# A change to a kernel

A Trainium2 kernel in raw Bass. Each change is traced through the code before it is run; then its result is given, and at the end why.

## The inputs

From the reference program:

~~~python
kernel_name = 'mk_conv_attn_hybrid_d2_conv_nchw256_r2_608108'
~~~

The reference program's inputs, by name, type and shape:

~~~text
x: float32 [8, 128, 32, 32]
L0_conv_wq: float32 [16, 128]
L0_conv_bq: float32 [16]
L0_conv_wk: float32 [16, 128]
L0_conv_bk: float32 [16]
L0_conv_wv: float32 [128, 128]
L0_conv_bv: float32 [128]
L1_attn_g_in_w: float32 [384, 128]
L1_attn_g_in_b: float32 [384]
L1_attn_g_out_w: float32 [128, 128]
L1_attn_g_out_b: float32 [128]
L1_attn_t_in_w: float32 [384, 128]
L1_attn_t_in_b: float32 [384]
L1_attn_t_out_w: float32 [128, 128]
L1_attn_t_out_b: float32 [128]
L1_attn_fus_w1: float32 [256, 256]
L1_attn_fus_b1: float32 [256]
L1_attn_fus_w2: float32 [128, 256]
L1_attn_fus_b2: float32 [128]
L1_attn_ffn_w1: float32 [256, 128]
L1_attn_ffn_b1: float32 [256]
L1_attn_ffn_w2: float32 [128, 256]
L1_attn_ffn_b2: float32 [128]
L1_attn_gn_g: float32 [128]
L1_attn_gn_b: float32 [128]
L1_attn_fn_g: float32 [128]
L1_attn_fn_b: float32 [128]
L1_ffn_gate_w: float32 [128, 8]
L1_ffn_gate_b: float32 [8]
L1_ffn_w1: float32 [8, 128, 512]
L1_ffn_b1: float32 [8, 512]
L1_ffn_w2: float32 [8, 512, 128]
L1_ffn_b2: float32 [8, 128]
~~~

## The kernel

This version passes the check below. Parts that the changes do not touch are left out, as marked.

~~~python
from contextlib import ExitStack
import numpy as np
import concourse.bass as bass
from concourse import mybir
F32 = mybir.dt.float32
BF16 = mybir.dt.bfloat16
U32 = mybir.dt.uint32
ALU = mybir.AluOpType
ACT = mybir.ActivationFunctionType
AX = mybir.AxisListType
P = 128
B = 8
N = 1024
C = 128
NT = N // P
HT = NT // 2
HN = N // 2
D = 16
HEADS = C // D
# ... lines 20 to 32 left out
KROWS = TERMS * D
# ... lines 34 to 37 left out
CAP = (5 * B * N) // (4 * E)
CT = CAP // P
FF = 512
FC = FF // P
# ... lines 42 to 46 left out
ONEHOT_STEP = 6
ROUTE_STEPS = 23
NORM_STEPS = 5
# ... lines 50 to 76 stand in the diff
    [("o_tokens", q, h) for q in range(QUADS) for h in range(2)]
    + [("o_channels", w, h) for w in range(2) for h in range(2)]
    + [u for h in range(2) for u in [("fuse1", 0, h), ("fuse1", 1, h), ("fuse2", h)]]
# ... lines 80 to 82 left out
TAIL_TURN = {u: n for n, u in enumerate(TAIL_USES)}
TAIL_COUNT = (B - 1) * (len(TAIL_USES) + 2) + 2
# ... lines 85 to 87 left out
END_TURN = {u: n for n, u in enumerate(END_USES)}
# ... lines 89 to 91 left out
PARTS = {
    "score_tile": [("pe", 0.22, 0.22), ("act", 0.54, 0.1)],
    "pv_group": [("pe", 1.0, 0.25)],
    "weights": [("sp", 3.0, 15.0), ("pe", 8.0, 0.2), ("dve", 8.0, 0.2), ("act", 0.1, 0.2)],
# ... lines 96 to 99 left out
    "load_x": [("sp", 0.4, 9.0)],
    "x_tokens": [("pe", 0.5, 0.3), ("act", 0.55, 0.1)],
    "conv_qk": [("pe", 0.9, 0.3), ("act", 1.25, 0.1)],
    "split": [("dve", 1.3, 0.2), ("act", 1.0, 0.2)],
    "split_low0": [("dve", 1.3, 0.2), ("sp", 0.4, 4.5)],
    "split_low": [("dve", 1.3, 0.2), ("sp", 1.3, 4.5)],
    "conv_stacks": [("sp", 5.5, 2.5)],
    "conv_v": [("pe", 0.87, 0.3), ("dve", 0.6, 0.1)],
    "conv_max": [("pe", 0.22, 0.22), ("dve", 0.6, 0.1)],
    "conv_guard": [("dve", 1.2, 0.1), ("pe", 0.1, 0.3), ("act", 0.3, 0.2), ("sp", 2.1, 2.5)],
    "conv_exp": [("pe", 0.22, 0.22), ("act", 0.54, 0.1)],
    "conv_pv": [("pe", 1.85, 0.25), ("dve", 0.5, 0.1)],
    "a_channels": [("pe", 0.45, 0.3), ("act", 0.54, 0.1)],
# ... lines 113 to 120 stand in the diff
    "recall": [("sp", 0.9, 8.5)],
    "bias": [("pool", 4.9, 0.2)],
    "local_dot": [("sp", 0.9, 6.0), ("pool", 3.6, 0.2)],
# ... lines 124 to 165 left out
EARLIER = {"head": 0.0, "maxima": 5.0, "scores": 0.0, "tail": 0.0, "local": 1.0}
# ... lines 167 to 173 left out
class Steps:
    def __init__(self):
        self.steps = []
        self.found = {}
        self.uses = {}
        self.keep_from = None
        self.keeps_on = False
    def add(self, chain, ahead, step, *before, banks=None, at=0.0):
        n = len(self.steps)
        deps = [(self.found[x], None) for x in before if x in self.found]
        held = None
        if banks:
            name, count = banks
            uses = self.uses.setdefault(name, [])
            if len(uses) >= count:
                held = uses[-count]
# ... lines 190 to 195 stand in the diff
        for n, (chain, ahead, step, deps, held, from_) in enumerate(self.steps):
            for k, (engine, time, arrives) in enumerate(PARTS[step[0]]):
                b = set()
                if k:
                    b.add(len(parts) - 1)
# ... lines 201 to 206 left out
                last_in[chain, engine] = len(parts)
                if engine == "pe":
                    part_of[n, "read"] = len(parts) + (1 if k + 1 < len(PARTS[step[0]]) else 0)
                part_of[n, "end"] = len(parts)
                parts.append((engine, time + BESIDES[engine], arrives, (ahead, step)))
                early.append(EARLIER.get(chain, 0.0))
                ready.append(from_)
                before.append(b)
        way = [0.0] * len(parts)
        for k in reversed(range(len(parts))):
            way[k] += parts[k][1] + parts[k][2]
            for b in before[k]:
                way[b] = max(way[b], way[k])
        done, free, orders = {}, {}, {}
        opens, left = [[] for _ in parts], [len(b) for b in before]
        for k, b in enumerate(before):
            for x in b:
                opens[x].append(k)
        todo = [k for k in range(len(parts)) if not left[k]]
        while todo:
            at = {}
            for k in todo:
                at[k] = max([free.get(parts[k][0], 0.0), ready[k]] + [done[b] for b in before[k]])
            first = min(at.values())
            k = min((k for k in at if at[k] <= first + TOGETHER), key=lambda k: (-way[k] - early[k], k))
            engine, time, arrives, step = parts[k]
            gap = at[k] - free.get(engine, 0.0)
            if engine == "pe" and self.keeps_on and step[1][0].startswith("end_") and gap > KEEP_OVER:
                orders[engine].append((step[0], ("end_keep_on", int(gap * KEEP_SHARE / KEEP_TAKES))))
# ... lines 236 to 238 left out
            orders.setdefault(engine, []).append(step)
            todo.remove(k)
            for x in opens[k]:
                left[x] -= 1
                if not left[x]:
                    todo.append(x)
# ... lines 245 to 265 stand in the diff
    s.add("head", a, ("stats_t", h), (a, ("conv_pv", HT * h + HT - 1)))
    s.add("head", a, ("norm_t", h), (a, ("stats_t", h)), (a - 1, ("keep",)))
def conv_half(s, a, h, ps=HEAD_PS):
    for j in range(NT):
        conv_exp(s, a, h, j, ps, (a, ("conv_pv", HT - 1)))
    for i in range(HT * h, HT * h + HT):
        conv_pv(s, a, i, ps)
    conv_norm(s, a, h)
def first_conv(s, a, ps):
    for use in FIRST_CONV:
        if use[0] == "conv_exp":
            conv_exp(s, a, use[1], use[2], ps)
        else:
            conv_pv(s, a, use[1], ps)
            if use[1] % HT == HT - 1:
                conv_norm(s, a, use[1] // HT)
def head_b(s, a, ps=HEAD_PS):
    s.add("head", a, ("keep",), (a, ("norm_t", 1)))
    for h in range(2):
# ... lines 285 to 295 stand in the diff
              (a, ("query_stacks", quad, t // (TILES // 2))), banks=MAX_PS)
    s.add("maxima", a, ("guard", quad), (a, ("max_tile", quad, TILES - 1)), banks=MAX_PS)
    s.add("maxima", a, ("guard_rows", quad), (a, ("guard", quad)),
          (a, ("guard_rows", 0)) if quad else (a - 1, ("guard_rows", 1)))
def scores(s, a, quad):
# ... lines 301 to 307 left out
    for n in range(TILES):
        s.add("scores", a, ("score_tile", quad, n), (a, ("guard_rows", quad)), (a, ("pv_group", quad, n // QH - 2)),
              banks=SCORE_PS)
# ... lines 311 to 313 left out
def local_attention(s, a):
    for g in range(NT // 2):
        s.add("local", a, ("local_dot", g), (a, ("local_out", g - 1)) if g else (a - 1, ("local_out", NT // 2 - 1)),
              (a, ("local_qkv", NT - 2)), (a, ("local_qkv", NT - 1)))
# ... lines 318 to 320 left out
def tail_a(s, a):
    for q in range(QUADS):
        for h in range(2):
            s.add("tail", a, ("o_tokens", q, h), (a, ("o_copy", q, h)), banks=TAIL_PS)
    s.add("tail", a, ("recall",), (a, ("keep",)), (a - 1, ("store_t2",)))
    for w in range(2):
        for h in range(2):
            s.add("tail", a, ("o_channels", w, h), (a, ("o_tokens", 1, 1)),
                  *([(a, ("local_out", NT // 2 - 1))] if w else []), banks=TAIL_PS)
# ... lines 330 to 365 left out
def values(s, a):
    for h in range(2):
        s.add("tail", a, ("global_v", h), (a, ("a_channels", 1)), (a - 1, ("pv_group", 1, GROUPS - 1)), banks=TAIL_PS)
def end_of_half(s, a, h):
    chain, ps = f"end{h}", (f"end{h}", 2)
    def add(name, *args, ps=None, before=()):
        s.add(chain, a, ("end_" + name, h, *args), *before, banks=ps)
# ... lines 373 to 399 left out
def all_steps():
    s = Steps()
    s.add("x", 0, ("load_x",))
    s.add("x", 0, ("weights",))
    head_a(s, 0, EARLY_PS)
    s.add("x", 1, ("load_x",), (0, ("conv_v", 1)))
    first_conv(s, 0, EARLY_PS)
    head_b(s, 0, EARLY_PS)
    stacks(s, 0, 0)
    stacks(s, 0, 1)
    values(s, 0)
    head_a(s, 1, EARLY_PS)
    conv_half(s, 1, 0, EARLY_PS)
    maxima(s, 0, 0)
    for a in range(B):
        if a + 2 < B:
            s.add("x", a + 2, ("load_x",), (a + 1, ("conv_v", 1)))
        if a:
            tail_a(s, a - 1)
            tail_b(s, a - 1)
        local_attention(s, a)
        maxima(s, a, 1)
        if a + 1 < B:
            conv_half(s, a + 1, 1)
            head_b(s, a + 1)
        scores(s, a, 0)
        scores(s, a, 1)
        if a + 1 < B:
            stacks(s, a + 1, 0)
            maxima(s, a + 1, 0)
            stacks(s, a + 1, 1)
            values(s, a + 1)
        if a + 2 < B:
            head_a(s, a + 2)
            conv_half(s, a + 2, 0)
    s.add("tail", B - 1, ("recall",), (B - 1, ("keep",)), (B - 2, ("store_t2",)))
    s.add("tail", B - 1, ("bias",), (B - 1, ("recall",)))
# ... lines 437 to 443 stand in the diff
    x_b = x.rearrange("b c h w -> b c (h w)")
    out_b = out.rearrange("b c h w -> b c (h w)")
    parts_d = nc.dram_tensor("parts_d", [B, 3, 2 * D, N], BF16).ap()
    gparts_d = nc.dram_tensor("gparts_d", [B, 2, HEADS, 3, D, N], BF16).ap()
    kv_d = nc.dram_tensor("kv_d", [B, N + 2 * PAD, 2 * C], F32)
    kv_a = kv_d.ap()
    ql_d = nc.dram_tensor("ql_d", [B, N, C], F32).ap()
    kept_d = nc.dram_tensor("kept_d", [B, 2, P, NT, C], F32).ap()
    t2_d = nc.dram_tensor("t2_d", [B * N, C], F32).ap()
    rows_d = nc.dram_tensor("rows_d", [E * CAP, ROW], F32).ap()
    ctx = ExitStack()
    with ctx:
        def sb(name, shape, dt=F32):
            return ctx.enter_context(nc.sbuf_tensor(name, shape, dt))
        def sem(name):
            return ctx.enter_context(nc.semaphore(name))
        bank = [ctx.enter_context(nc.psum_tensor(f"bank{i}", [P, HN], F32)) for i in range(8)]
        early_ps = [bank[k] for k in EARLY_BANKS]
# ... lines 462 to 475 left out
        cqkT = sb("cqkT", [P, 2 * D])
# ... lines 477 to 494 left out
        split_x = sb("split_x", [P, N])
        parts = sb("parts", [P, 3, N], BF16)
        cq_stack = sb("cq_stack", [P, N], BF16)
        ck_stack = sb("ck_stack", [P, N], BF16)
        cprob = sb("cprob", [P, NT, HN])
        cv_tok = sb("cv_tok", [P, NT, C + 1])
        t_tok = sb("t_tok", [P, NT, C])
        a_tok = sb("a_tok", [P, NT, C])
# ... lines 503 to 563 left out
        w1_e = [m[:, 0:FF] for m in (x_cm, split_x)]
        w2_e = [m[:, FF:2 * FF].rearrange("p (f c) -> p f c", c=C) for m in (x_cm, split_x)]
# ... lines 566 to 568 left out
        odd_e = hid[:, :, :].rearrange("p a b -> p (a b)")[:, 0:3 * HN].rearrange("p (k n) -> p k n", k=3).bitcast(U32)
# ... lines 570 to 572 left out
        end_tanh = [[cprob[:, 2 * h + m, :] for m in range(2)] for h in range(2)]
        end_half = [[cprob[:, 4 + 2 * h + m, :] for m in range(2)] for h in range(2)]
        end_grecip = [sb(f"end_grecip{h}", [P, HT, QH]) for h in range(2)]
        end_mv = [sb(f"end_mv{h}", [P, HT, 2]) for h in range(2)]
        nat = cprob[:, :, :].rearrange("p a b -> p (a b)")
        fin_tok = [m[:, HT * h:HT * h + HT, :] for m in (a_tok, t_old) for h in range(2)]
        fin_cm = [hid[:, k, h * HN:(h + 1) * HN] for k in range(2) for h in range(2)]
# ... lines 580 to 588 left out
        x_in = sem("x_in")
        kept = sem("kept")
        recalled = sem("recalled")
        head_full = sem("head_full")
# ... lines 593 to 599 stand in the diff
        cpv_made = sem("cpv_made")
        crecip_made = sem("crecip_made")
# ... lines 602 to 677 left out
        fin_made = [sem(f"fin_made{k}") for k in range(ENDS)]
        fin_out = [sem(f"fin_out{k}") for k in range(ENDS)]
        def after(eng, s, count):
# ... lines 681 to 693 stand in the diff
            return early_ps[k], head_full
        def head_filled(eng, b, use):
            after(eng, head_full, head_turn(b, use) + 1)
# ... lines 697 to 702 left out
            after(eng, head_free[k], n + 1)
        def key_slot(b, quad):
            return k_stack[(QUADS * b + quad) % KEY_SLOTS]
# ... lines 706 to 711 stand in the diff
            if isinstance(b, int) and b == 0 and h == 1:
                return prob[:, :, :, :].rearrange("p a b c -> p (a b) c")
            return cprob[:, :, :]
        def tail_done(eng, b, use):
            after(eng, tail_free, tail_count(b, use) + 1)
        def tail_count(b, use):
            if use[0] == "global_v":
                return (0 if isinstance(b, int) and b == 0 else (b - 1) * (TAIL_TURNS + 2) + 2) + use[1]
# ... lines 720 to 726 left out
        def end_read_once(eng, h, *use):
            n = END_TURN[use]
            eng.wait_ge(end_free[h][n % 2], sum(END_READERS[n % 2:n:2]) + 1)
# ... lines 730 to 736 stand in the diff
        BIAS_ROWS = ["conv", "gq", "gk", "go", "to", "fus0", "fus1", "ffn0", "ffn1"]
        COL = {n: i for i, n in enumerate(BIAS_ROWS)}
        NAT = [("cqk", None, 2 * D), ("cv", wv, P), ("bias", None, len(BIAS_ROWS))]
# ... lines 740 to 759 left out
        TARGET["bias"] = cols[:, 0:len(BIAS_ROWS)]
# ... lines 761 to 765 left out
        def _(sp):
            def n_at(i, rows_=P, first=0):
                return nat[first:first + rows_, i * C:(i + 1) * C]
# ... lines 769 to 792 left out
            loads += [(gn_cols[:, k:k + 1], v.rearrange("(c a) -> c a", a=1)) for k, v in enumerate((gn_g, gn_b))]
            assert len(loads) == WEIGHT_LOADS, len(loads)
            assert first_loads == FIRST_LOADS, first_loads
            sp.dma_start(x_cm[:, :], x_b[0]).then_inc(x_in, 16)
            for dst, src in loads[:FIRST_LOADS]:
                sp.dma_start(dst, src).then_inc(first_in, 16)
            def weights(b):
                for dst, src in loads[FIRST_LOADS:]:
                    sp.dma_start(dst, src).then_inc(weights_in, 16)
            def zero_scratch():
                sp.wait_ge(consts_made, 1)
                for n in range(B):
# ... lines 805 to 809 left out
            def load_x(b):
                if isinstance(b, int) and b == 0:
                    return
                head_filled(sp, b - 1, ("conv_v", 1))
                sp.dma_start(x_cm[:, :], x_b[b]).then_inc(x_in, 16)
            def keep(b):
                after(sp, a_made, (b + 1) * 2)
                sp.dma_start(kept_d[b, 0], t_tok[:, :, :]).then_inc(kept, 16)
                sp.dma_start(kept_d[b, 1], a_tok[:, :, :]).then_inc(kept, 16)
            def recall(b):
                after(sp, kept, (b + 1) * 32)
                sp.dma_start(t_old[:, :, :], kept_d[b, 0]).then_inc(recalled, 16)
                sp.dma_start(a_old[:, :, :], kept_d[b, 1]).then_inc(recalled, 16)
# ... lines 823 to 832 stand in the diff
                after(sp, split_out, b * 16 + 16)
                for r in range(TERMS):
                    sp.dma_start(cq_stack[D * r:D * r + D, :], parts_d[b, Q_PART[r], 0:D, :])\
                      .then_inc(cstacks_in, 16)
                    sp.dma_start(ck_stack[D * r:D * r + D, :], parts_d[b, K_PART[r], D:2 * D, :])\
                      .then_inc(cstacks_in, 16)
                if isinstance(b, int) and b == 0:
                    zero_scratch()
            def conv_guard(b):
                head_done(sp, b, ("conv_guard",))
# ... lines 843 to 845 left out
            def local_qkv(b, i):
                head_done(sp, b, ("local_qkv", i))
# ... lines 848 to 850 left out
            def stack_runs(b, w, st, quad, n, in_sem):
                src = gparts_d[b, w].rearrange("h s d n -> (s d) h n")
                for r, part, k in RUNS[w]:
                    sp.dma_start(st[D * r:D * (r + k), :, n],
                                 src[D * part:D * (part + k), quad * QH:(quad + 1) * QH, n]).then_inc(in_sem, 16)
# ... lines 856 to 866 stand in the diff
                for s in range(3):
                    dst = q_stack[quad][KROWS + s:KROWS + s + 1, :, :].rearrange("a h (t p) -> a (h t) p", p=P)
                    sp.dma_start(dst, gneg_rows[s * QH * NT:(s + 1) * QH * NT, :]).then_inc(guard_in[quad], 16)
            def local_dot(b, g):
                if not (isinstance(b, int) and b == 0 and g == 0):
# ... lines 872 to 889 left out
            walk("sp", dict(end_store=end_store, load_x=load_x, weights=weights, keep=keep, recall=recall, split_low=split_low, split_low0=split_low0, conv_stacks=conv_stacks,
                          conv_guard=conv_guard, local_qkv=local_qkv, key_stacks=key_stacks, query_stacks=query_stacks,
# ... lines 892 to 911 left out
            sp.wait_ge(rows_out, B * NT * 16)
# ... lines 913 to 925 left out
        def _(pool):
# ... lines 927 to 971 left out
            def factors(st, m, scale, shift, stats_sem, free_sem, step_sem, made_sem, n, used):
# ... lines 973 to 990 left out
                tt(shift, m[:, 0, :], scale, ALU.mult).then_inc(made_sem, 1)
# ... lines 992 to 1020 left out
            def bias(b):
# ... lines 1022 to 1070 left out
            pool.wait_ge(t2_out, (B - 1) * 16)
            pool.wait_ge(end_t2_out, 2 * 16)
            for e in range(E):
                for i in range(CT):
                    if i * P % HN == 0:
                        pool.wait_ge(ey_made[i * P // HN], e + 1)
# ... lines 1077 to 1080 left out
        def _(pe):
# ... lines 1082 to 1094 left out
            def weights(b):
# ... lines 1096 to 1100 left out
                for k, w in enumerate("gt"):
                    mm(bank[6 + k][:, 0:2 * C], nat[:, WO[w] * C:(WO[w] + 1) * C], f1T[k], start=True, stop=True)\
                        .then_inc(weights_filled, 1)
                for m in range(2):
                    for k, name in enumerate(("go", "to")):
# ... lines 1106 to 1109 left out
            def x_tokens(b, h):
                ps, full = head_fill(pe, b, ("x_tokens", h))
                after(pe, x_in, (b + 1) * 16)
                for i in range(HT):
                    last = turn(ps[:, i * C:(i + 1) * C], x_cm[:, (HT * h + i) * P:(HT * h + i + 1) * P])
# ... lines 1115 to 1120 stand in the diff
                for i in range(HT):
                    last = mm(ps[:, i * C:(i + 1) * C], x_cm[:, (HT * h + i) * P:(HT * h + i + 1) * P], cvw[:, :],
                              start=True, stop=True)
                last.then_inc(full, 1)
            def conv_max(b, t):
                ps, full = head_fill(pe, b, ("conv_max", t))
# ... lines 1127 to 1129 left out
                mm(ps[:, :], cq_stack[0:KROWS, i * P:(i + 1) * P], ck_stack[0:KROWS, j * HN:(j + 1) * HN],
                   start=True, stop=True).then_inc(full, 1)
            def conv_guard(b):
                ps, full = head_fill(pe, b, ("conv_guard",))
                if isinstance(b, int) and b == 0:
# ... lines 1135 to 1138 left out
            def conv_exp(b, h, j):
                ps, full = head_fill(pe, b, ("conv_exp", h, j))
                if h == 0 and j == 0:
                    after(pe, cguard_in, (b + 1) * 48)
                mm(ps[:, :], ck_stack[0:KM, j * P:(j + 1) * P], cq_stack[0:KM, h * HN:(h + 1) * HN],
                   start=True, stop=True).then_inc(full, 1)
            def conv_pv(b, i):
                ps, full = head_fill(pe, b, ("conv_pv", i))
                if i % HT == 0:
                    head_done(pe, b, ("conv_exp", i // HT, NT - 1))
# ... lines 1149 to 1152 left out
            def a_channels(b, h):
# ... lines 1154 to 1158 left out
            def global_qk(b, w, h):
                ps, full = head_fill(pe, b, ("global_qk", w, h))
                head_done(pe, b, ("a_channels", h))
                mm(ps[:, :], gT[:, w, :], a_cm[:, h * HN:(h + 1) * HN], start=True, stop=True).then_inc(full, 1)
            def local_qkv(b, i):
# ... lines 1164 to 1180 left out
            def max_tile(b, quad, n):
# ... lines 1182 to 1187 left out
                mm(max_ps[max_bank(n)][:, :], q_stack[quad][0:KROWS, h, i * P:(i + 1) * P],
                   key_slot(b, quad)[0:KROWS, h, j * HN:(j + 1) * HN], start=True, stop=True).then_inc(max_full, 1)
# ... lines 1190 to 1194 left out
            def score_tile(b, quad, n):
# ... lines 1196 to 1204 left out
                mm(score_ps[n % 2][:, :], key_slot(b, quad)[0:KM, h, j * P:(j + 1) * P],
                   q_stack[quad][0:KM, h, half * HN:(half + 1) * HN], start=True, stop=True).then_inc(score_full, 1)
# ... lines 1207 to 1281 left out
            def end_fill(h, *use):
# ... lines 1283 to 1287 left out
                else:
                    pe.wait_ge(max_free, B * 2 * (TILES + 1))
# ... lines 1290 to 1362 left out
            walk("pe", dict(end_keep_on=end_keep_on, end_o_tokens=end_o_tokens, end_o_channels=end_o_channels, end_fuse1=end_fuse1,
                          end_fuse2=end_fuse2, end_x1_channels=end_x1_channels, end_ffn1=end_ffn1, end_ffn2=end_ffn2,
                          end_n2_channels=end_n2_channels, end_logits=end_logits, end_ranks=end_ranks, weights=weights, x_tokens=x_tokens, conv_qk=conv_qk, conv_v=conv_v, conv_max=conv_max,
                          conv_guard=conv_guard, conv_exp=conv_exp, conv_pv=conv_pv, a_channels=a_channels,
                          global_qk=global_qk, local_qkv=local_qkv, global_v=global_v, max_tile=max_tile,
# ... lines 1368 to 1414 left out
            with pe.Fori(0, 2 * B // ENDS) as r:
# ... lines 1416 to 1422 left out
        def _(act):
            def to(dst, src, **kw):
                return nc.scalar.activation(dst, src, ACT.Identity if kw else ACT.Copy, **kw)
            act.wait_ge(ident_made, 2)
            to(warm[:, :], ident[:, 0:1])
            act.wait_ge(weights_used, FIRST)
            def weights(b):
                act.wait_ge(weights_used, len(NAT) + 5)
            def x_tokens(b, h):
                ps, free = head_read(act, b, ("x_tokens", h))
                if h == 0 and not (isinstance(b, int) and b == 0):
                    after(act, kept, b * 32)
                to(t_tok[:, HT * h:HT * h + HT, :], ps[:, :].rearrange("p (t c) -> p t c", c=C))\
# ... lines 1436 to 1448 stand in the diff
            def global_qk(b, w, h):
                if w == 0:
                    split_load(b, ("global_qk", w, h), 1, h, C, hcols[:, 0:1], 0.25)
                else:
                    split_load(b, ("global_qk", w, h), 2, h, C, cols[:, COL["gk"]:COL["gk"] + 1], 1.0)
            def conv_guard(b):
                ps, free = head_read(act, b, ("conv_guard",))
                after(act, cguard_in, b * 48)
                to(cneg_rows[:, :], ps[:, :].bitcast(BF16)[0:3 * NT, 0:P]).then_inc(free, 1)
            def conv_exp(b, h, j):
# ... lines 1459 to 1464 stand in the diff
                if h == 0 and not (isinstance(b, int) and b == 0):
                    tail_done(act, b - 1, ("global_v", 1))
                to(a_cm[:, h * HN:(h + 1) * HN], ps[:, :]).then_inc(free, 1)
# ... lines 1468 to 1474 stand in the diff
                return last
            def half(h):
                return slice(HT * h, HT * h + HT)
            def norm_t(b, h):
                if h == 0:
                    after(act, kept, b * 32)
                after(act, norm_rstd, b * 2 + h + 1)
                normalise(a_tok[:, half(h), :], t_tok[:, half(h), :], rstd, shift).then_inc(a_made, 1)
# ... lines 1483 to 1489 left out
            def norm_t2(b, h):
                if h == 0 and not (isinstance(b, int) and b == 0):
                    after(act, rows_out, b * NT * 16)
                tail_normalise(b, 4 + h, x1[:, half(h), :], rows[:, half(h), :])
            def score_tile(b, quad, n):
                after(act, score_full, b * 2 * TILES + quad * TILES + n + 1)
                g, h = n // QH, n % QH
                if h == 0 and not (isinstance(b, int) and b == 0 and quad == 0 and g < 2):
                    after(act, pv_made, b * 2 * GROUPS + quad * GROUPS + g - 1)
                nc.scalar.activation(prob[:, g % 2, h, :], score_ps[n % 2][:, :], ACT.Exp).then_inc(exp_made, 1)
            def o_copy(b, quad, h):
                after(act, pv_made, b * 2 * GROUPS + quad * GROUPS + (h + 1) * NT)
                if not (isinstance(b, int) and b == 0):
                    tail_done(act, b - 1, ("o_tokens", quad, h))
                to(o_raw[:, quad, h, :], o_ps[:, :]).then_inc(o_copied, 1)
            def local_max(b, g):
                after(act, local_step, b * 28 + 7 * g + 4)
                nc.scalar.activation(ls[:, :, :, :], ls[:, :, :, :], ACT.Exp, scale=float(1.0 / np.sqrt(LD)))\
# ... lines 1508 to 1510 left out
            def o_channels(b, w, h):
                tail_wait(b, ("o_channels", w, h))
                to(y_cm[:, w, h * HN:(h + 1) * HN], tail_ps[:, :]).then_inc(tail_free, 1)
            def silu(b, use, count, bias):
# ... lines 1515 to 1518 left out
                to(half_t[:, :], tail_ps[:, :], bias=bias, scale=0.5).then_inc(tail_free, 1)
# ... lines 1520 to 1527 left out
            def n2_channels(b, h):
                tail_wait(b, ("n2_channels", h))
                to(y_cm[:, 1, h * HN:(h + 1) * HN], tail_ps[:, :]).then_inc(tail_free, 1)
# ... lines 1531 to 1533 left out
            def end_o_channels(b, h, w):
                ps, free = end_filled(act, h, "o_channels", w)
                tail_done(act, b - 1, ("logits",) if w else ("ffn1", 1, 1))
                to(y_cm[:, w, h * HN:(h + 1) * HN], ps[:, :]).then_inc(free, 1)
            def end_tanh_of(h, use, m, bias):
                ps, free = end_filled(act, h, use, m)
                nc.scalar.activation(end_tanh[h][m], ps[:, :], ACT.Tanh, bias=bias, scale=0.5).then_inc(free, 1)
# ... lines 1541 to 1550 left out
            def end_n2_channels(b, h):
                ps, free = end_filled(act, h, "n2_channels")
                to(y_cm[:, 1, h * HN:(h + 1) * HN], ps[:, :]).then_inc(free, 1)
# ... lines 1554 to 1557 left out
            walk("act", dict(end_o_channels=end_o_channels, end_fuse1=end_fuse1, end_x1_channels=end_x1_channels,
                           end_ffn1=end_ffn1, end_n2_channels=end_n2_channels, end_ranks=end_ranks, weights=weights, split=split, norm_t=norm_t, norm_u=norm_u, norm_v=norm_v, norm_t2=norm_t2,
                           x_tokens=x_tokens, conv_qk=conv_qk, conv_guard=conv_guard, conv_exp=conv_exp,
                           a_channels=a_channels, global_qk=global_qk, score_tile=score_tile, o_copy=o_copy,
                           local_max=local_max, o_channels=o_channels, fuse1=fuse1, x1_channels=x1_channels, ffn1=ffn1,
                           n2_channels=n2_channels, ranks=ranks))
            def expert_columns(e):
                if e:
                    act.wait_ge(eh_full, e * FC * 3)
                for c, (lo, n) in enumerate(XT_CHUNKS):
                    act.wait_ge(ext_full, e * 3 + c + 1)
                    to(x_e[:, lo:lo + n], bank[c % 2][:, 0:n]).then_inc(ext_free, 1)
            def expert_hidden(e):
                for f in range(FC):
                    for c, (lo, n) in enumerate(XT_CHUNKS):
# ... lines 1573 to 1576 left out
                        nc.scalar.activation(hid_e[f][:, lo:lo + n], bank[2 + u % 4][:, 0:n], ACT.Relu,
                                             bias=b1c[:, e * FC + f:e * FC + f + 1]).then_inc(eh_free, 1)
# ... lines 1579 to 1583 left out
            with act.Fori(0, 2 * B // ENDS) as r:
                for k in range(ENDS):
                    act.wait_ge(fin_full[k], r + 1)
                    act.wait_ge(fin_out[k], r * 16)
                    to(fin_cm[k], bank[k][:, :]).then_inc(fin_made[k], 1)
                    act.wait_ge(fin_made[k], r + 1)
                    act.dma_start(out_b[r * (ENDS // 2) + k // 2, :, k % 2 * HN:(k % 2 + 1) * HN], fin_cm[k])\
                       .then_inc(fin_out[k], 16)
            for k in range(ENDS):
                act.wait_ge(fin_out[k], 2 * B // ENDS * 16)
        @block.vector
        def _(dve):
# ... lines 1596 to 1602 left out
            def weights(b):
# ... lines 1604 to 1606 left out
                for k, w in enumerate((fgT, flT)):
# ... lines 1608 to 1618 left out
                v.tensor_scalar(hcols[:, 1:3], hcols[:, 5:7], 0.5, None, ALU.mult).then_inc(weights_used, 1)
            def split(b, w):
                r = slice(0, 2 * D if w == 0 else C)
# ... lines 1622 to 1632 stand in the diff
                ps, free = head_read(dve, b, ("conv_v", h))
                v.tensor_tensor(cv_tok[:, HT * h:HT * h + HT, 0:C], ps[:, :].rearrange("p (t c) -> p t c", c=C),
                                bc[:, BC["bv"], None, :].to_broadcast([P, HT, C]), ALU.add)\
                    .then_inc(free, 1)
            def conv_max(b, t):
                ps, free = head_read(dve, b, ("conv_max", t))
                v.tensor_reduce(cmax[:, t // 2, t % 2:t % 2 + 1], ps[:, :], AX.X, ALU.max)\
                    .then_inc(free, 1)
            def neg_parts(maxima, neg, rest, parts_, step, n):
                v.tensor_reduce(neg, maxima, AX.X, ALU.max, negate=True).then_inc(step, 1)
                after(dve, step, n + 1)
                v.tensor_copy(parts_[:, 0, :], neg).then_inc(step, 1)
                after(dve, step, n + 2)
                v.tensor_tensor(rest, neg, parts_[:, 0, :], ALU.subtract).then_inc(step, 1)
                after(dve, step, n + 3)
                v.tensor_copy(parts_[:, 1, :], rest).then_inc(step, 1)
                after(dve, step, n + 4)
                v.tensor_tensor(rest, rest, parts_[:, 1, :], ALU.subtract).then_inc(step, 1)
                after(dve, step, n + 5)
                v.tensor_copy(parts_[:, 2, :], rest).then_inc(step, 1)
            def conv_guard(b):
                head_done(dve, b, ("conv_max", 2 * NT - 1))
                if isinstance(b, int) and b == 0:
                    dve.wait_ge(consts_made, 2)
                neg_parts(cmax[:, :, :], cneg[:, :], crest[:, :], cneg_parts, cguard_step, b * 6)
            def conv_pv(b, i):
                ps, free = head_read(dve, b, ("conv_pv", i))
                v.reciprocal(crecip[:, i:i + 1], ps[:, C:C + 1]).then_inc(crecip_made, 1)
                after(dve, crecip_made, b * NT + i + 1)
                if i == 0:
                    head_done(dve, b, ("x_tokens", 1))
# ... lines 1664 to 1673 left out
            def local_qkv(b, i):
# ... lines 1675 to 1680 left out
            def global_v(b, h):
# ... lines 1682 to 1684 left out
                v.tensor_tensor(v_tok[:, HT * h:HT * h + HT, :, 0:D],
                                tail_ps[:, :].rearrange("p (t h d) -> p t h d", h=HEADS, d=D),
                                bc[:, BC["gv"], :].rearrange("p (h d) -> p h d", d=D)[:, None, :, :]
                                .to_broadcast([P, HT, HEADS, D]), ALU.add).then_inc(tail_free, 1)
# ... lines 1689 to 1708 left out
            def o_tokens(b, quad, h):
# ... lines 1710 to 1712 left out
                v.reciprocal(grecip[:, :, :], ps[:, :, :, D]).then_inc(grecip_made, 1)
# ... lines 1714 to 1717 left out
            def local_max(b, g):
# ... lines 1719 to 1730 left out
                v.tensor_tensor(ls[:, :, :, :], ls[:, :, :, :], lmx[:, :, None, :].to_broadcast([P, 2, WIN, LH]),
                                ALU.subtract).then_inc(local_step, 1)
# ... lines 1733 to 1828 left out
            def end_o_tokens(b, h, quad):
                ps, free = end_filled(dve, h, "o_tokens", quad)
                ps = ps[:, :].rearrange("p (t h c) -> p t h c", h=QH, c=CG)
                v.reciprocal(end_grecip[h][:, :, :], ps[:, :, :, D]).then_inc(end_recip[h], 1)
                dve.wait_ge(end_recip[h], quad + 1)
                v.tensor_tensor(og_tok[:, HT * h:HT * h + HT, quad, :, :], ps[:, :, :, 0:D],
                                end_grecip[h][:, :, :, None].to_broadcast([P, HT, QH, D]), ALU.mult).then_inc(free, 1)
            def end_silu(h, use, m, bias, n):
# ... lines 1837 to 1841 left out
                v.tensor_scalar(end_half[h][m], ps[:, :], 0.5, bias, ALU.mult, ALU.add).then_inc(free, 1)
# ... lines 1843 to 2008 left out
~~~

## The check

Each version is built for the chip and then run in the instruction-level simulator with its race detector on. The run must end, and the outputs must be finite and agree with the reference within bounds. A version can fail by a data race, a semaphore race, a deadlock, NaN or inf, wrong values, a read of memory that it has not written, or a refusal by the build. The simulator fills memory that was never written with NaN and refuses most reads of bytes that still belong to an earlier tile. The race detector takes semaphore waits and drains, with what follows from them, as order. Queue order serves between TensorE's matmuls and transposes, except in the row-tile case below; on another engine it does not order a compute instruction's write after an earlier compute instruction's read, whatever the distance. It also counts as data races, when nothing orders them, two engines on one PSUM bank and 32-partition quadrant, reads included; two matmuls from different row tiles of one tiling mode into one bank and quadrant; and two Pool instructions in which different Q7 cores both read or both write the same 16 partitions, the cores being counted from each operand's start partition. A wait on an engine's compute instruction covers its earlier compute instructions. Most reads of SBUF or PSUM bytes last written under another tensor's name are refused, padding included.

## Change 1, to the kernel above

~~~diff
--- before.py
+++ after.py
@@ -50,27 +50,10 @@
 SCRATCH_LOADS = 2 * B + E * CT // NT
 XT_CHUNKS = [(0, 512), (512, 512), (1024, 256)]
 MASKED = -1.0e30
-LOCAL_AFTER = [range(0, 2), range(2, NT)]
-HEAD_USES = (
-    [("conv_qk", h) for h in range(2)] + [("x_tokens", h) for h in range(2)]
-    + [("conv_v", h) for h in range(2)] + [("conv_max", t) for t in range(2 * NT)] + [("conv_guard",)]
-    + [u for h in range(2) for u in
-       [("conv_exp", h, j) for j in range(NT)] + [("conv_pv", i) for i in range(HT * h, HT * h + HT)]]
-    + [("a_channels", h) for h in range(2)]
-    + [u for w in range(2) for u in
-       [("global_qk", w, h) for h in range(2)] + [("local_qkv", i) for i in LOCAL_AFTER[w]]]
-)
-HEAD_TURN = {u: n for n, u in enumerate(HEAD_USES)}
-HEAD_TURNS = len(HEAD_USES)
 FIRST_CONV = ([("conv_exp", 0, j) for j in range(NT)]
               + [u for i in range(HT) for u in (("conv_exp", 1, 2 * i), ("conv_exp", 1, 2 * i + 1), ("conv_pv", i))]
               + [("conv_pv", i) for i in range(HT, NT)])
-FIRST_HEAD_TURN = dict(HEAD_TURN)
-FIRST_HEAD_TURN.update({u: HEAD_TURN["conv_exp", 0, 0] + n for n, u in enumerate(FIRST_CONV)})
-assert sorted(FIRST_HEAD_TURN.values()) == list(range(HEAD_TURNS))
 EARLY_BANKS = [0, 4, 5]
-EARLY_USES = HEAD_TURNS + HEAD_TURN["conv_pv", HT - 1] + 1
-EARLY_ON = [len(range(k, EARLY_USES, len(EARLY_BANKS))) for k in range(len(EARLY_BANKS))]
 ENDS = 4
 MAX_BANKS = 3
 TAIL_USES = (
@@ -113,8 +96,8 @@
     "keep": [("sp", 1.0, 4.0)],
     "global_qk": [("pe", 0.88, 0.3), ("act", 1.2, 0.1)],
     "local_qkv": [("pe", 0.65, 0.3), ("dve", 0.5, 0.2), ("sp", 0.9, 2.5)],
-    "key_stacks": [("sp", 1.4, 8.0)],
-    "query_stacks": [("sp", 1.4, 6.0)],
+    "key_stacks": [("sp", 1.4, 5.2)],
+    "query_stacks": [("sp", 1.4, 3.2)],
     "global_v": [("pe", 0.88, 0.3), ("dve", 0.6, 0.1)],
     "o_tokens": [("pe", 0.46, 0.3), ("dve", 0.65, 0.1)],
     "o_channels": [("pe", 0.45, 0.3), ("act", 0.54, 0.1)],
@@ -190,6 +173,8 @@
             uses.append(n)
         self.steps.append((chain, ahead, step, deps, held, at))
         self.found[ahead, step] = n
+    def turns(self, banks):
+        return {(self.steps[n][1], self.steps[n][2]): k for k, n in enumerate(self.uses[banks])}
     def plan(self):
         parts, before = [], []
         part_of, last_in, early, ready = {}, {}, [], []
@@ -245,21 +230,30 @@
         return orders
 HEAD_PS, EARLY_PS = ("head", 1), ("head", len(EARLY_BANKS))
 TAIL_PS, MAX_PS, SCORE_PS = ("tail", 1), ("max", 3), ("score", 2)
+def split_of(s, a, w, low, after):
+    s.add("split", a, ("split", w), (a, after))
+    s.add("split", a, low, (a, ("split", w)))
 def head_a(s, a, ps=HEAD_PS):
     for h in range(2):
-        s.add("head", a, ("conv_qk", h), (a, ("load_x",)), (a - 1, ("split_low", 2)), banks=ps)
-    s.add("head", a, ("split", 0), (a, ("conv_qk", 1)))
-    s.add("head", a, ("split_low0",), (a, ("split", 0)))
-    s.add("head", a, ("conv_stacks",), (a, ("split_low0",)))
+        s.add("head", a, ("conv_qk", h), (a, ("load_x",)), (a - 1, ("keep",)), banks=ps)
+    split_of(s, a, 0, ("split_low0",), ("conv_qk", 1))
+    s.add("split", a, ("conv_stacks",), (a, ("split_low0",)), (a - 1, ("conv_exp", 1, NT - 1)))
     for h in range(2):
         s.add("head", a, ("x_tokens", h), (a, ("load_x",)), (a - 1, ("keep",)), banks=ps)
     for h in range(2):
         s.add("head", a, ("conv_v", h), banks=ps)
+    if a:
+        local_rows(s, a - 1, ps)
     for t in range(2 * NT):
         s.add("head", a, ("conv_max", t), (a, ("conv_stacks",)), banks=ps)
     s.add("head", a, ("conv_guard",), (a, ("conv_max", 2 * NT - 1)), banks=ps)
+def local_rows(s, a, ps):
+    for i in range(NT):
+        s.add("head", a, ("local_qkv", i), (a, ("a_channels", 1)),
+              (a, ("local_qkv", i - 2)) if i >= 2 else (a - 1, ("local_qkv", i + NT - 2)), banks=ps)
 def conv_exp(s, a, h, j, ps, *before):
-    s.add("head", a, ("conv_exp", h, j), (a, ("conv_guard",)), (a, ("weights",)), *before, banks=ps)
+    s.add("head", a, ("conv_exp", h, j), (a, ("conv_guard",)), (a, ("weights",)), (a - 1, ("split_low", 1)),
+          *before, banks=ps)
 def conv_pv(s, a, i, ps):
     s.add("head", a, ("conv_pv", i), (a, ("conv_exp", i // HT, NT - 1)), banks=ps)
 def conv_norm(s, a, h):
@@ -285,11 +279,11 @@
         s.add("head", a, ("a_channels", h), (a, ("norm_t", h)), (a - 1, ("global_v", 1)), banks=ps)
     for w in range(2):
         for h in range(2):
-            s.add("head", a, ("global_qk", w, h), (a, ("a_channels", h)), (a, ("split_low", 1) if w else ("split_low0",)), banks=ps)
-        s.add("head", a, ("split", 1 + w), (a, ("global_qk", w, 1)))
-        s.add("head", a, ("split_low", 1 + w), (a, ("split", 1 + w)))
-        for i in LOCAL_AFTER[w]:
-            s.add("head", a, ("local_qkv", i), (a, ("a_channels", 1)), (a, ("local_qkv", i - 2)), banks=ps)
+            s.add("head", a, ("global_qk", w, h), (a, ("a_channels", h)),
+                  *([(a - 1, ("split_low", 2)), (a, ("split_low0",))] if w else []), banks=ps)
+        split_of(s, a, 1 + w, ("split_low", 1 + w), ("global_qk", w, 1))
+    if a == B - 1:
+        local_rows(s, a, ps)
 def maxima(s, a, quad):
     for t in range(TILES):
         s.add("maxima", a, ("max_tile", quad, t), (a, ("key_stacks", quad)),
@@ -437,7 +431,7 @@
     for h in range(2):
         end_of_half(s, B - 1, h)
     s.keep_from = (B - 1, ("pv_group", 1, GROUPS - 1))
-    return s.plan()
+    return s.plan(), s.turns("head")
 def hybrid_kernel(nc, x, wq, bq, wk, bk, wv, bv, g_in_w, g_in_b, g_out_w, g_out_b, t_in_w, t_in_b, t_out_w,
                   t_out_b, fus_w1, fus_b1, fus_w2, fus_b2, ffn_w1, ffn_b1, ffn_w2, ffn_b2, gn_g, gn_b, fn_g,
                   fn_b, gate_w, gate_b, w1, b1, w2, b2, out):
@@ -593,7 +587,7 @@
         head_free = [sem(f"head_free{k}") for k in range(len(EARLY_BANKS))]
         split_step = sem("split_step")
         split_out = sem("split_out")
-        gsplit_out = sem("gsplit_out")
+        gsplit_out = [sem(f"gsplit_out{w}") for w in range(2)]
         cstacks_in = sem("cstacks_in")
         cguard_step = sem("cguard_step")
         cguard_in = sem("cguard_in")
@@ -681,13 +675,12 @@
             if not isinstance(count, int) or count > 0:
                 eng.wait_ge(s, count)
         def head_turn(b, use):
-            first = isinstance(b, int) and b == 0
-            return b * HEAD_TURNS + (FIRST_HEAD_TURN if first else HEAD_TURN)[use]
+            return head_turns[b, use]
         def head_seat(b, use):
             n = head_turn(b, use)
-            if isinstance(n, int) and n < EARLY_USES:
+            if n < EARLY_USES:
                 return n % len(EARLY_BANKS), n // len(EARLY_BANKS)
-            return 0, b * HEAD_TURNS + (HEAD_TURN[use] - sum(EARLY_ON[1:]))
+            return 0, n - sum(EARLY_ON[1:])
         def head_fill(pe, b, use):
             k, n = head_seat(b, use)
             after(pe, head_free[k], n)
@@ -706,6 +699,14 @@
         def max_at(n):
             half, m = n // (TILES // 2), n % (TILES // 2)
             return m // NT, HT * half + m % NT // 2, m % 2
+        flat = cprob[:, :, :].rearrange("p a b -> p (a b)")
+        def split_home(b, w):
+            if w == 1:
+                return flat[:, 0:3 * HN].bitcast(BF16).rearrange("p (s n) -> p s n", s=3), flat[:, 3 * HN:5 * HN]
+            if w == 0 and b:
+                return (flat[:, 5 * HN:8 * HN].bitcast(BF16).rearrange("p (s n) -> p s n", s=3),
+                        a_tok[:, :, :].rearrange("p t c -> p (t c)"))
+            return parts[:, :, :], split_x[:, :]
         def part_at(w, s):
             return 2 - s if w == 2 else s
         def conv_prob(b, h):
@@ -730,7 +731,9 @@
         def end_done(eng, h, *use):
             n = END_TURN[use]
             eng.wait_ge(end_free[h][n % 2], sum(END_READERS[n % 2:n + 1:2]))
-        orders = all_steps()
+        orders, head_turns = all_steps()
+        EARLY_USES = head_turns[1, ("conv_pv", HT - 1)] + 1
+        EARLY_ON = [len(range(k, EARLY_USES, len(EARLY_BANKS))) for k in range(len(EARLY_BANKS))]
         def walk(name_, steps):
             for b, (name, *args) in orders[name_]:
                 steps[name](b, *args)
@@ -823,10 +826,11 @@
             def split_low(b, w):
                 after(sp, split_step, b * 9 + 3 * w + 3)
                 for s in range(3):
-                    sp.dma_start(gparts_d[b, w - 1, :, s], parts[:, s, :]).then_inc(gsplit_out, 16)
+                    sp.dma_start(gparts_d[b, w - 1, :, s], split_home(b, w)[0][:, s, :])\
+                      .then_inc(gsplit_out[w - 1], 16)
             def split_low0(b):
                 after(sp, split_step, b * 9 + 3)
-                sp.dma_start(parts_d[b].rearrange("s c n -> c s n"), parts[0:2 * D, :, :]).then_inc(split_out, 16)
+                sp.dma_start(parts_d[b].rearrange("s c n -> c s n"), split_home(b, 0)[0][0:2 * D]).then_inc(split_out, 16)
             def conv_stacks(b):
                 if not (isinstance(b, int) and b == 0):
                     head_filled(sp, b - 1, ("conv_exp", 1, NT - 1))
@@ -856,11 +860,11 @@
             def query_stacks(b, quad, h):
                 if b:
                     after(sp, score_full, (b - 1) * 2 * TILES + quad * TILES + TILES // 2 * (h + 1))
-                after(sp, gsplit_out, b * 96 + 48)
+                after(sp, gsplit_out[0], b * 48 + 48)
                 stack_runs(b, 0, q_stack[quad], quad, slice(h * HN, (h + 1) * HN), queries_in[quad][h])
             def key_stacks(b, quad):
                 after(sp, score_full, (2 * b + quad - KEY_SLOTS + 1) * TILES)
-                after(sp, gsplit_out, b * 96 + 96)
+                after(sp, gsplit_out[1], b * 48 + 48)
                 stack_runs(b, 1, key_slot(b, quad), quad, slice(0, N), keys_in[quad])
             def guard_rows(b, quad):
                 after(sp, max_free, b * 2 * (TILES + 1) + (quad + 1) * (TILES + 1))
@@ -1115,6 +1119,7 @@
                 last.then_inc(full, 1)
             def conv_qk(b, h):
                 ps, full = head_fill(pe, b, ("conv_qk", h))
+                after(pe, x_in, (b + 1) * 16)
                 mm(ps[0:2 * D, :], cqkT[:, :], x_cm[:, h * HN:(h + 1) * HN], start=True, stop=True).then_inc(full, 1)
             def conv_v(b, h):
                 ps, full = head_fill(pe, b, ("conv_v", h))
@@ -1436,13 +1441,15 @@
                     .then_inc(free, 1)
             def split_load(b, use, w, h, rows_, bias, scale):
                 ps, free = head_read(act, b, use)
-                if h == 0:
-                    if w:
-                        after(act, split_out, b * 16 + 16)
-                    after(act, gsplit_out, b * 96 + 48 * max(w - 1, 0))
+                if h == 0 and w == 0:
+                    after(act, kept, b * 32)
+                if h == 0 and w == 2:
+                    after(act, split_out, 16)
+                    after(act, gsplit_out[1], b * 48)
                 n = slice(h * HN, (h + 1) * HN)
-                to(parts[0:rows_, part_at(w, 0), n], ps[0:rows_, :], bias=bias, scale=scale)
-                to(split_x[0:rows_, n], ps[0:rows_, :], bias=bias, scale=scale)\
+                parts_, rest = split_home(b, w)
+                to(parts_[0:rows_, part_at(w, 0), n], ps[0:rows_, :], bias=bias, scale=scale)
+                to(rest[0:rows_, n], ps[0:rows_, :], bias=bias, scale=scale)\
                     .then_inc(free, 1)
             def conv_qk(b, h):
                 split_load(b, ("conv_qk", h), 0, h, 2 * D, cols[0:2 * D, COL["conv"]:COL["conv"] + 1], 1.0)
@@ -1459,6 +1466,8 @@
                 ps, free = head_read(act, b, ("conv_exp", h, j))
                 if j == 0 and not (isinstance(b, int) and b == 0):
                     head_filled(act, b - 1 if h == 0 else b, ("conv_pv", NT - 1 if h == 0 else HT - 1))
+                    if h == 0:
+                        after(act, gsplit_out[0], b * 48)
                 nc.scalar.activation(conv_prob(b, h)[:, j, :], ps[:, :], ACT.Exp).then_inc(free, 1)
             def a_channels(b, h):
                 ps, free = head_read(act, b, ("a_channels", h))
@@ -1468,7 +1477,8 @@
             def split(b, w):
                 r = slice(0, 2 * D if w == 0 else C)
                 after(act, split_step, b * 9 + 3 * w + 1)
-                to(parts[r, part_at(w, 1), :], split_x[r, :]).then_inc(split_step, 1)
+                parts_, rest = split_home(b, w)
+                to(parts_[r, part_at(w, 1), :], rest[r, :]).then_inc(split_step, 1)
             def normalise(dst, src, scale, shift_):
                 for i in range(HT):
                     last = to(dst[:, i, 0:C], src[:, i, :], scale=scale[:, i:i + 1], bias=shift_[:, i:i + 1])
@@ -1622,11 +1632,14 @@
                 uses = [("conv_qk",), ("global_qk", 0), ("global_qk", 1)][w]
                 head_done(dve, b, (*uses, 1))
                 n = b * 9 + 3 * w
-                v.tensor_tensor(split_x[r, :], split_x[r, :], parts[r, part_at(w, 0), :], ALU.subtract).then_inc(split_step, 1)
+                parts_, rest = split_home(b, w)
+                v.tensor_tensor(rest[r, :], rest[r, :], parts_[r, part_at(w, 0), :], ALU.subtract).then_inc(split_step, 1)
             def split_low(b, w):
                 r = slice(0, 2 * D if w == 0 else C)
                 after(dve, split_step, b * 9 + 3 * w + 2)
-                v.tensor_tensor(parts[r, part_at(w, 2), :], split_x[r, :], parts[r, part_at(w, 1), :], ALU.subtract).then_inc(split_step, 1)
+                parts_, rest = split_home(b, w)
+                v.tensor_tensor(parts_[r, part_at(w, 2), :], rest[r, :], parts_[r, part_at(w, 1), :], ALU.subtract)\
+                    .then_inc(split_step, 1)
             def split_low0(b):
                 split_low(b, 0)
             def conv_v(b, h):
~~~

### Trace

1. The hunks in order.
- Constants: the `HEAD_USES` turn tables, `LOCAL_AFTER`, `EARLY_USES` and `EARLY_ON` go.
- `PARTS`: two planner times change.
- `Steps.turns`: numbers the uses of a bank pool.
- `split_of`, `head_a`, `local_rows`, `conv_exp`, `head_b`: splits and `conv_stacks` move to a "split" chain; `local_qkv` of a-1 moves behind `conv_v` of a; dependencies change.
- `all_steps` also returns head turns; the early counts are formed from them.
- `gsplit_out` becomes two semaphores.
- `split_home`: w=1 lives in `cprob` 0..4; w=0 with b>0 in `cprob` 5..7 and `a_tok`; the rest stay in `parts`, `split_x`.
- SP `split_low`, `split_low0`, `query_stacks`, `key_stacks` follow the new homes and semaphores.
- PE `conv_qk` waits `x_in`.
- ACT `split_load`, `split` and DVE `split`, `split_low` use the homes; `split_load` and `conv_exp` get new waits.

2. Do turns and banks still agree? Head 0 has 2+2+2+16+1+16+8+2+4 = 53 uses. `head_a(1)` places `conv_qk`, `x_tokens`, `conv_v` (6), then 8 `local_qkv` of 0, then 17; `conv_half(1, 0)` adds 12. So `(1, conv_pv 3)` has turn 53+6+8+17+11 = 95 and `EARLY_USES` is 96, exactly the old 61+34+1. `EARLY_ON` is 32 each. Turn 96 gets seat 0, count 96-64 = 32, following bank 0's 32 early uses (0..31). A middle use keeps `n - 64` in step with `head_free[0]`. All head-bank steps are added in chain "head", and `head_full` counts PE fills in that list. The names `EARLY_USES` and `EARLY_ON` are assigned before `walk` calls anything, so the closures find them. Counts agree.

3. Shapes of the homes. `flat[:, 0:3 * HN]` is 1536 fp32, bitcast to 3072 bf16, rearranged to 3 by 1024; `flat[:, 3 * HN:5 * HN]` is 1024 fp32. `flat[:, 5 * HN:8 * HN]` is again 3 by 1024 bf16 and ends at 4096, the width of `cprob`. `a_tok` viewed `p (t c)` is 1024 wide. All starts are on partition 0 and aligned, written and read under one tensor name each. The DMA source `split_home(b, 0)[0][0:2 * D]` is 32 by 3 by 1024, matching `parts_d[b]` rearranged to c s n. No illegal operand.

4. Does w=1 overwrite probabilities still being read? ACT `global_qk(b, 0, 0)` writes `cprob` 0..4, in the head chain after `norm_t(b, 1)`. That step ran `after(act, norm_rstd, b * 2 + h + 1)`, with 2b+2. The statistics producing it are planned behind `conv_pv(b, 7)`; their runtime waits are in left-out lines, unchanged. PE's `conv_pv` reads were consumed by DVE through `head_read` first. For b=0 the h=1 probabilities lie in `prob`, and `nat` was read by the weight preparation before `conv_exp` could use `cprob`. The order rests on that statistics chain, which `norm_t` already needed for correct data.

5. Does the next `conv_exp` destroy w=1 parts before their DMA? `conv_exp(b, 0, 0)` now has `after(act, gsplit_out[0], b * 48)`. For b=1 this is 48, all three DMAs of batch 0; b=2 is 96; b=7 is 336. The DMA itself came after `split_step` b*9+6, so the DVE and ACT reads of the rest in `cprob` 3..4 are finished too. Later j follow on ACT after the wait. The Trainium skill's DMA page says a full 16 per transfer means that all data landed, so 48 for three is sound provided no later batch adds early; batch 1 cannot reach `global_qk` before this wait. Closed by that line.

6. Does w=0 of b≥1 collide in `cprob` 5..7 or `a_tok`? `split_load` at h=0 has `after(act, kept, b * 32)`. `keep(b-1)` waits `a_made` 2b, so both `norm_t(b-1, ·)` finished, the `conv_pv` reads before them, and both DMA reads of `a_tok` are complete. PE `a_channels(b-1)` also reads `a_tok`; those fills precede `conv_qk(b)` in `head_full`, which ACT waits for, and PE completes matmuls in order. The w=1 region of b-1, 0..4, is disjoint from 5..7, so it may still be draining. Three readers, three orders found.

7. The reverse direction: `conv_exp(b, 0, 5)` and `norm_t(b, 0)` overwrite that home. `conv_stacks` has `after(sp, split_out, b * 16 + 16)`, then its loads feed `conv_max`, the guard and `conv_exp` through `cstacks_in` and `cguard_in` (some PE lines left out, unchanged). The `split_out` increment follows `split_step` b*9+3, so DVE's last read of `a_tok` as rest is over as well. The overwrite follows the read.

8. `parts` and `split_x` are now for (0, w=0) and all w=2. ACT waits `split_out` 16 and `gsplit_out[1]` b*48 at w=2, h=0. For b=0: 16 and nothing; b=3: 144, the three earlier batches; b=7: 336. w=1 no longer needs either wait, since it writes elsewhere. No stale reader remains.

9. Could `split_step` counts mix batches, now that the splits are in another chain? DVE issues `split(b, w)` (+1), ACT waits b*9+3w+1 and adds 1, DVE `split_low` waits +2 and adds 1. The chain runs 0, 1, 2 of b, then 0 of b+1; a single DVE sequence alternates with ACT's answer, so each value has one source. With b=1, w=0: waits 10, 11, 12. DVE's start also waits `head_done` of use h=1, which, by completion cover on ACT, includes h=0 even on another early bank. Whether the left-out `last_in` lines keep a chain's order per engine cannot be read, but the old counts relied on chains in the same way.

10. Do the split semaphores invite a semaphore race? `gsplit_out[0]` of b+1 begins after step 5's wait; `gsplit_out[1]` of b+1 after step 8's wait for (b+1)*48. `split_out` of b+1 is issued on SP after `conv_stacks(b)` waited for b's value. `query_stacks` and `key_stacks` wait b*48+48, the final count for b. Each threshold has one set of increments.

11. Can a new wait deadlock? The plan is topological if its dependencies include the waits. `conv_exp` has `(a - 1, ("split_low", 1))`; `conv_qk` has `(a - 1, ("keep",))` and `load_x`; w=1 of the loop has `(a - 1, ("split_low", 2))` and `split_low0`; `conv_stacks` names `(a - 1, conv_exp 1 7)`. All of these are added earlier in `all_steps`. `local_dot(a)` needs `local_qkv(a)`, added in `head_a(a+1)` before loop turn a, or in `head_b(7)` in turn 6. No cycle.

12. Moved `local_qkv(b-1)` reads `a_cm` later. ACT rewrites `a_cm` at `a_channels(b)`, whose fill follows these matmuls on PE; `head_read` therefore covers them. The staging order stays i = 0..7 per batch, with `(a - 1, ("local_qkv", i + NT - 2))` linking batches: 0 to 6, 1 to 7. The staging waits are left out. `conv_qk` gains `x_in` (b+1)*16, and `load_x(b)` waits the fill of `conv_v(b-1, 1)`, behind both `conv_qk` reads. This holds.

13. At the end, `end_tanh` and `end_half` reuse `cprob`. `query_stacks(7)` waited `gsplit_out[0]` 384 before any score of batch 7, which the end steps follow. `fin_tok` on `a_tok` is later still. Expert weights in `split_x` follow `key_stacks(7)`, with 384 on `gsplit_out[1]`; their exact wait is left out.

14. Weighing: no fault was found. The riskiest access is ACT's `conv_qk(b)` write into `a_tok` and `cprob` 5..7, closed by `after(act, kept, b * 32)` with the `head_full` wait; second is `conv_exp` over the w=1 home, closed by `after(act, gsplit_out[0], b * 48)`. The remaining doubt lies in left-out readers and planner lines. The forecast is a pass.

Verdict before the run: it passes the check (chance of passing: 83 in 100).

### Result

The version passed the check. It also gave the right result on a Trainium2 chip.

## Why change 1 passed

A near version failed with a semaphore race:

~~~text
SemaphoreRace: SP (I-164) waits for semaphore $118 gsplit_out >= 48, which can be met by SP (I-156) (incremented it to 16), SP (I-157) (incremented it to 32), SP (I-158) (incremented it to 48) and also by SP (I-160) (incremented it to 64), SP (I-161) (incremented it to 80), SP (I-162) (incremented it to 96): on hardware the wait may pass after either.
~~~

From that version to this one:

~~~diff
--- before.py
+++ after.py
@@ -588,5 +588,5 @@
         split_step = sem("split_step")
         split_out = sem("split_out")
-        gsplit_out = sem("gsplit_out")
+        gsplit_out = [sem(f"gsplit_out{w}") for w in range(2)]
         cstacks_in = sem("cstacks_in")
         cguard_step = sem("cguard_step")
@@ -827,5 +827,6 @@
                 after(sp, split_step, b * 9 + 3 * w + 3)
                 for s in range(3):
-                    sp.dma_start(gparts_d[b, w - 1, :, s], split_home(b, w)[0][:, s, :]).then_inc(gsplit_out, 16)
+                    sp.dma_start(gparts_d[b, w - 1, :, s], split_home(b, w)[0][:, s, :])\
+                      .then_inc(gsplit_out[w - 1], 16)
             def split_low0(b):
                 after(sp, split_step, b * 9 + 3)
@@ -860,9 +861,9 @@
                 if b:
                     after(sp, score_full, (b - 1) * 2 * TILES + quad * TILES + TILES // 2 * (h + 1))
-                after(sp, gsplit_out, b * 96 + 48)
+                after(sp, gsplit_out[0], b * 48 + 48)
                 stack_runs(b, 0, q_stack[quad], quad, slice(h * HN, (h + 1) * HN), queries_in[quad][h])
             def key_stacks(b, quad):
                 after(sp, score_full, (2 * b + quad - KEY_SLOTS + 1) * TILES)
-                after(sp, gsplit_out, b * 96 + 96)
+                after(sp, gsplit_out[1], b * 48 + 48)
                 stack_runs(b, 1, key_slot(b, quad), quad, slice(0, N), keys_in[quad])
             def guard_rows(b, quad):
@@ -1445,5 +1446,5 @@
                 if h == 0 and w == 2:
                     after(act, split_out, 16)
-                    after(act, gsplit_out, b * 96)
+                    after(act, gsplit_out[1], b * 48)
                 n = slice(h * HN, (h + 1) * HN)
                 parts_, rest = split_home(b, w)
@@ -1467,5 +1468,5 @@
                     head_filled(act, b - 1 if h == 0 else b, ("conv_pv", NT - 1 if h == 0 else HT - 1))
                     if h == 0:
-                        after(act, gsplit_out, (b - 1) * 96 + 48)
+                        after(act, gsplit_out[0], b * 48)
                 nc.scalar.activation(conv_prob(b, h)[:, j, :], ps[:, :], ACT.Exp).then_inc(free, 1)
             def a_channels(b, h):
~~~

The easiest place to break is the count that tells SP a split has reached `gparts_d`. In the kernel before the change, w=1 and w=2 both used `parts`, and ACT ran `after(act, gsplit_out, b * 96 + 48 * max(w - 1, 0))`. Thus w=2 of batch 0 could not start until w=1's three transfers had brought `gsplit_out` to 48, and one semaphore sufficed.

`split_home` moves w=1 into `cprob`, so w=2 need not wait for w=1's transfers, and that wait is gone. In the near version all six transfers of a batch may then be in flight on one semaphore. The message shows it: a wait for 48 can be met by I-156 to I-158 and also by I-160 to I-162. I-164 is likely the first `query_stacks`; the message names no function. The deciding rule is in the message and in the Trainium skill's DMA page: transfers in flight that share a semaphore can fill each other's count, so queries could be loaded from data not yet landed.

Here `.then_inc(gsplit_out[w - 1], 16)` gives each split its own count. `query_stacks` waits for `gsplit_out[0]` at `b * 48 + 48`, `key_stacks` for `gsplit_out[1]`. The next batch's additions follow ACT's `after(act, gsplit_out[0], b * 48)` and `after(act, gsplit_out[1], b * 48)`, so each threshold has one set of increments.

The trace in hindsight. The forecast was right. Step 10 decided it: it ties each threshold to one batch's increments on one semaphore, using the waits of steps 5 and 8. It does not spell out that w=1 and w=2 transfers of one batch can now overlap, which is why the split into two semaphores is needed.

One detail of step 6 is false: it speaks of "both DMA reads of `a_tok`", but `keep` reads `t_tok` with one DMA and `a_tok` with the other. `kept` at `b * 32` covers both, so the order it finds stands. Recounted: 53 uses in head 0, turn 95 for `(1, conv_pv 3)`, 32 early uses per bank, 384 as the last value of each `gsplit_out`.

Steps 4, 6, 7, 9, 12 and 13 rest partly on left-out lines: the statistics waits, PE's `a_channels` and `conv_max`, the planner's `last_in` lines, the staging waits and the expert loads. The simulator pass settles those doubts for the checker; the chip gave the right result as well.

To carry over. When a change gives two DMA groups separate buffers and drops the wait that kept them apart, check whether they still share a completion semaphore. With both in flight, a wait for the first group's count can be met by the second's increments.
